# A change to a kernel

A Trainium2 kernel in raw Bass. Each change is traced through the code before it is run; then its result is given, and at the end why.

## The inputs

From the reference program:

~~~python
kernel_name = 'mk_flamingo_gated_d2_seqx_r8_71bb53'
~~~

The reference program's inputs, by name, type and shape:

~~~text
x: float32 [16, 64, 512]
ctx_1024: float32 [16, 64, 128]
_lenS2: int32 [16]
mask_SxS2_ff0: float32 [64, 64]
g_xattn: float32 [2]
g_ffn: float32 [2]
L0_xattn_L_sy: float32 [64, 64]
L0_xattn_L_gy_w: float32 [64, 128]
L0_xattn_L_gy_b: float32 [64]
L0_xattn_L_yy_w: float32 [512, 64]
L0_xattn_L_yy_b: float32 [512]
L0_xattn_L_ys: float32 [256, 512]
L0_xattn_L_ss: float32 [256, 64]
L0_xattn_L_gs_w: float32 [256, 128]
L0_xattn_L_gs_b: float32 [256]
L0_xattn_Wa_s: float32 [64, 64]
L0_xattn_Wa_h: float32 [64, 128]
L0_xattn_ba: float32 [64]
L0_xattn_conv_w: float32 [10, 1, 101]
L0_xattn_Wa_f: float32 [64, 10]
L0_xattn_va: float32 [64]
L0_ffn_gate_w: float32 [16, 512]
L0_ffn_bias: float32 [16]
L0_ffn_Wg: float32 [16, 256, 512]
L0_ffn_Wu: float32 [16, 256, 512]
L0_ffn_Wd: float32 [16, 512, 256]
L0_ffn_Sg: float32 [256, 512]
L0_ffn_Su: float32 [256, 512]
L0_ffn_Sd: float32 [512, 256]
L1_ffn_gate_w: float32 [16, 512]
L1_ffn_w_gate_up: float32 [16, 256, 512]
L1_ffn_w_down: float32 [16, 512, 128]
L1_ffn_shared_w_gate_up: float32 [1024, 512]
L1_ffn_shared_w_down: float32 [512, 512]
~~~

## The kernel

This version passes the check below. Parts that the changes do not touch are left out, as marked.

~~~python
from contextlib import ExitStack
import numpy as np
import concourse.bass as bass
from concourse import mybir
ALU = mybir.AluOpType
ACT = mybir.ActivationFunctionType
AX = mybir.AxisListType
F32 = mybir.dt.float32
F16 = mybir.dt.float16
BF16 = mybir.dt.bfloat16
I32 = mybir.dt.int32
U32 = mybir.dt.uint32
P = 128
B, L, H = 16, 64, 512
T, D, HS = 64, 128, 64
A, FCH, KW = 64, 10, 101
NTOK = B * L
NT = NTOK // P
HC = H // P
PAD = 13
KWP = KW + 2 * PAD
NU = T // 2
GROUPS = [(0, 12), (12, 18), (18, 32)]
CHUNKS = [(0, 6), (6, 12), (12, 18), (18, 25), (25, 32)]
E = 16
G, R, HD = 8, 4, 16
EPS = 1e-5
PSCALE = 1024.0
class Moe:
    def __init__(self, tag, inter, top, shared):
        self.tag, self.I, self.K, self.shared = tag, inter, top, shared
        self.IC = inter // P
        self.NB = NTOK * top // P + E - 1
        assert self.NB % 4 == 3
class Turn:
    def __init__(self, j, c):
        self.j, self.c = j, c
        self.par, self.slot = c % 2, c % 4
        self.n = 4 * j + c
        self.h = 2 * j + c // 2
        self.q = j + c // 4
    def next(self, d=1):
        return Turn(self.j, self.c + d)
MOES = [Moe("f0", 256, 4, 1), Moe("f1", 128, 2, 2)]
NEG = -1e30
# ... lines 46 to 68 left out
def build(nc, a, out, stage):
    _, where = constants()
    with ExitStack() as ctx:
        def sb(name, shape, dt=F32):
            return ctx.enter_context(nc.sbuf_tensor(name, shape, dt))
        def ps(name, shape=(P, 512)):
            return ctx.enter_context(nc.psum_tensor(name, list(shape), F32))
        def sem(name):
            return ctx.enter_context(nc.semaphore(name))
        bank = [ps(f"bank{i}") for i in range(8)]
        const = sb("const", [P, sum(n for _, n in where.values())])
        def cn(name, rows=P):
            at, n = where[name]
            return const[0:rows, at:at + n]
        ident = cn("ident")
        xres = sb("xres", [P, NT, H])
# ... lines 85 to 90 left out
        gates_g = sb("gates_g", [P, 4])
        ctxT = sb("ctxT", [D, T, B])
        ctxP = sb("ctxP", [P, 8, D])
        lens_i = sb("lens_i", [B, 1], I32)
        lens_f = sb("lens_f", [B, 1])
        maskb = sb("maskb", [B, T])
        lys = sb("lys", [P, HC, 4 * HS])
        lss = sb("lss", [HS, 4 * HS])
        lgs = sb("lgs", [D, 4 * HS])
        gsb = sb("gsb", [HS, 4])
        wasT = sb("wasT", [HS, 2, A])
        wahT = sb("wahT", [D, A])
        bacol = sb("bacol", [P, 1])
        convp = sb("convp", [FCH, KWP])
        wafT = sb("wafT", [FCH, A])
        va2 = sb("va2", [P, 2])
        lgyT = sb("lgyT", [D, HS])
        lsyT = sb("lsyT", [HS, HS])
        gyb = sb("gyb", [HS, 1])
        yyT = sb("yyT", [HS + 1, H])
        comb = sb("comb", [P, A])
        region = sb("region", [P, 3 * 4096])
        tr_f = region[:, 4096:8192]
        toep_w = region[:, 0:4096]
        toepA = toep_w[:, 0:2048].bitcast(BF16)
        toepB = toep_w[:, 2048:4096].bitcast(BF16)
        ctx3 = sb("ctx3", [P, 3, 8 * D], BF16)
        ctxr = sb("ctxr", [P, 8 * D])
        comb_d = nc.dram_tensor("comb_d", [P + T, A], F32).ap()
        enc = sb("enc", [P, NU * B])
        pre = region[0:HS, 8192:12288].rearrange("p (l g b) -> p l g b", l=L, g=4)
        ghist = sb("ghist", [D, L, B])
        shist = sb("shist", [HS, L + 1, B])
# ... lines 124 to 153 left out
        NYG = 8
        yrow = [hidT[:, i // 2, (i % 2) * H:(i % 2 + 1) * H] for i in range(NYG)]
        NBM = MOES[0].NB
        KM = MOES[0].K
# ... lines 158 to 192 left out
        hd = [nc.dram_tensor(f"hid_d{m}", [NTOK, H], F32).ap() for m in range(2)]
        yd = [nc.dram_tensor(f"y_d{m}", [mo.NB * P, H], F32).ap() for m, mo in enumerate(MOES)]
        amask = sb("amask", [P, T])
        ctxD = sb("ctxD", [P, B, D])
        qb = [sb(f"qb{i}", [P, R * L]) for i in range(2)]
# ... lines 198 to 201 left out
        ap_ = [encloc, pact]
        aT = [x[:, :].rearrange("p (c t) -> p c t", c=4) for x in (enc, th)]
        arec = [sb(f"arec{i}", [P, P]) for i in range(2)]
        attT = region[:, 8192:12288].rearrange("p (r t) -> p r t", r=R)
        def loc(u0, u1):
            n = max(n for n in range(3) if u0 >= GROUPS[n][0])
            return bank[(0, 1, 7)[n]][:, (u0 - GROUPS[n][0]) * B:(u1 - GROUPS[n][0]) * B]
        SW, RO, EB, AT, GT, RG = bank[4][:, 256:256 + B], bank[2], bank[3], bank[4], bank[5], bank[6]
        def gate(g):
            return RO[0:HS, 0:B] if g == 3 else RG[0:HS, g * B:(g + 1) * B]
        names = """x_in w_in dchain achain  rstd_rdy hid_rdy tr_rdy tr_used pre_mm pre_used toep_mm comb_rdy comb_st toep_in toep_hi toep_rest ctx_hi ctx_rest
        enc_mm enc_used w_ready init_rdy loc_rdy sw_rdy pact_rdy th_rdy al_rdy eb_rdy nmax_rdy p_rdy r_rdy at_rdy ae_rdy
        alT_rdy gt_rdy gT_rdy rg_rdy tg_rdy c2_rdy tc_rdy s_rdy prebuf_rdy ghist_rdy shist_rdy pb_free
        yg_mm yg_rdy y_mm x1_rdy out_done stat_rdy
        qkv_rdy as_mm  smx_rdy am_rdy aexp_rdy at_mm aT_rdy ao_mm ao_used attb_mm att_x""".split()
        for mo in MOES:
            names += [f"{mo.tag}_{n}" for n in """hid_st logit_mm  act_done exp_in route_oh pos_mm  hot_rdy hot_mm
            list_rdy eb_rdy w_in0 w_in1 w_in2 w_in3 xg_in0 xg_in1 xt_mm xt_rdy h_mm th_rdy  z_rdy zt_mm zt_rdy o_mm ob_rdy ob_st0 ob_st1
            sw_in sh_mm sh_th sh_z sh_zt sh_ztr sh_o sh_x yg_in0 yg_in1 yg_in2 yg_in3 yg_in4 yg_in5 yg_in6 yg_in7 yg_used""".split()]
        s = {n: sem(n) for n in names}
        block = ctx.enter_context(nc.Block())
        WLOADS = [(const[:, :], a["const"]), (ctxT[:, :, :], a["ctxT"]), (ctxP[:, :, :], a["ctxP"]), (lens_i[:, :], a["lens"]),
                  (lys[:, :, :], a["lysT"]), (lss[:, :], a["lssT"]), (lgs[:, :], a["lgsT"]), (gsb[:, :], a["gsb"]),
                  (wasT[:, 0, :], a["wasT"]), (wasT[:, 1, :], a["wasT"]), (wahT[:, :], a["wahT"]), (bacol[0:A, :], a["ba"]),
                  (bacol[A:P, :], a["ba"]), (wafT[:, :], a["wafT"]),
                  (lgyT[:, :], a["lgyT"]), (lsyT[:, :], a["lsyT"]), (gyb[:, :], a["gyb"]), (yyT[:, :], a["yyT"]),
                  (gates_g[:, :], a["gg"]), (gw[:, :, :, :], a["gw"]), (bias0[:, :], a["bias0"]),
                  (amask[0:T, :], a["amask"]), (amask[T:P, :], a["amask"]),
                  (ctxD[0:T, :, :], a["ctxD"]), (ctxD[T:P, :, :], a["ctxD"])]
        NW = len(WLOADS) + 3
        @block.sync
        def _(sp):
            for i in range(NT):
                sp.dma_start(xres[:, i, :], a["x"][i * P:(i + 1) * P, :]).then_inc(s["x_in"], 16)
            for dst, src in WLOADS:
                sp.dma_start(dst, src).then_inc(s["w_in"], 16)
            sp.wait_ge(s["init_rdy"], 1)
            sp.dma_start(convp[:, PAD:PAD + KW], a["convw"]).then_inc(s["w_in"], 16)
            sp.dma_start(va2[0:A, 1:2], a["va"]).then_inc(s["w_in"], 16)
            sp.dma_start(va2[A:P, 0:1], a["va"]).then_inc(s["w_in"], 16)
            sp.wait_ge(s["comb_rdy"], 1)
            sp.dma_start(comb_d[0:KWP, :], comb[0:KWP, :]).then_inc(s["comb_st"], 16)
            sp.wait_ge(s["comb_st"], 16)
            windows = bass.AP(comb_d.tensor, 0, [[A, T], [1, T * A]])
            for half in range(2):
                sp.dma_start(tr_f[half * T:(half + 1) * T, :], windows).then_inc(s["toep_in"], 16)
            def mixture(m):
                mo = MOES[m]
                q = lambda n: s[f"{mo.tag}_{n}"]
                for h in range(mo.shared):
                    if m == 0:
                        sp.wait_ge(s["yg_mm"], 1)
                    else:
                        sp.wait_ge(s["f0_o_mm"], 4 + MOES[0].NB)
                    sp.dma_start(wbuf1[h][:, :, :], a[f"s1_{m}"][h]).then_inc(q("sw_in"), 16)
                    sp.dma_start(wbuf2[h][:, :, :], a[f"s2_{m}"][h]).then_inc(q("sw_in"), 16)
                for i in range(NT):
                    sp.wait_ge(s["hid_rdy"], (2 * m + 1) * NT + i + 1)
                    sp.dma_start(hd[m][i * P:(i + 1) * P, :], hid[:, i, :]).then_inc(q("hid_st"), 16)
                sp.wait_ge(q("eb_rdy"), 1)
                sp.wait_ge(q("sh_o"), NT * mo.shared)
                def weights(b):
                    sp.wait_ge(q("o_mm"), b.n + 1)
                    e = sp.value_load(ebi[0:1, bass.ds(b.n, 1)], min_val=0, max_val=E - 1)
                    sp.dma_start(wbuf1[b.slot][:, :, 0:2 * mo.I], a[f"w1_{m}"][bass.ds(e, 1)].rearrange("x p c n -> (x p) c n")).then_inc(q(f"w_in{b.slot}"), 16)
                    sp.dma_start(wbuf2[b.slot][:, 0:mo.IC, :], a[f"w2_{m}"][bass.ds(e, 1)].rearrange("x p c n -> (x p) c n")).then_inc(q(f"w_in{b.slot}"), 16)
                def store(b):
                    sp.wait_ge(q("ob_rdy"), b.n + 2)
                    sp.dma_start(yd[m][bass.ds(b.n * P, P), :], ob[b.par][:, :]).then_inc(q(f"ob_st{b.par}"), 16)
                def step(b, more=True):
                    if more:
                        weights(b.next(3))
                    store(b)
                for c_ in range(3):
                    weights(Turn(0, c_))
                step(Turn(0, 0))
                with sp.Fori(0, (mo.NB - 7) // 4) as j:
                    for c_ in range(1, 5):
                        step(Turn(j, c_))
                for n in range(mo.NB - 6, mo.NB):
                    step(Turn(0, n), more=n + 3 < mo.NB)
            mixture(0)
            mixture(1)
            for i in range(NT):
                sp.wait_ge(s["f1_yg_used"], MOES[1].K * (i + 1))
                sp.dma_start(out[i * P:(i + 1) * P, :], xres[:, i, :]).then_inc(s["out_done"], 16)
            sp.wait_ge(s["out_done"], 16 * NT)
        @block.vector
        def _(v):
            ch = [0]
            def link(ins):
                ch[0] += 1
                ins.then_inc(s["dchain"], 1)
                v.wait_ge(s["dchain"], ch[0])
            v.memset(convp[:, :], 0.0)
            link(v.memset(va2[:, :], 0.0))
# ... lines 298 to 301 left out
            link(v.memset(yg[HS:HS + 1, :], 1.0))
            v.memset(prebuf[:, 0, 0:1], 0.0).then_inc(s["init_rdy"], 1)
            v.memset(ae[:, :, :], 0.0).then_inc(s["alT_rdy"], 1)
            v.memset(prebuf[:, 1, 0:1], 0.0).then_inc(s["s_rdy"], 1)
            def layernorm_stats():
                for i in range(NT):
                    ins = v.bn_stats(stats[:, i, :], xres[:, i, :])
                link(ins)
                for i in range(NT):
                    ins = v.bn_aggr(mv[:, i, :], stats[:, i, :])
                link(ins)
                v.tensor_scalar(vareps[:, :], mv[:, :, 1], EPS, None, ALU.add).then_inc(s["stat_rdy"], 1)
            def layernorm_apply(n):
                v.wait_ge(s["rstd_rdy"], n)
                if n >= 3:
                    v.wait_ge(s["f0_hid_st"], 16 * NT)
                for i in range(NT):
                    src, dst = xres[:, i, :], hid[:, i, :]
                    if n == 3:
                        src = src.rearrange("p (g r d) -> p g r d", g=G, r=R)
                        dst = dst.rearrange("p (r g d) -> p g r d", g=G, r=R)
                    v.tensor_scalar(dst, src, mv[:, i, 0:1], rstd[:, i:i + 1], ALU.subtract,
                                    ALU.mult).then_inc(s["hid_rdy"], 1)
            def transposed(n):
                for i in range(NT):
                    v.wait_ge(s["tr_rdy"], (n - 1) * NT + i + 1)
                    src = bank[i % 2][:, :].rearrange("p (c t) -> p c t", c=HC)
                    if n == 3:
                        dst = hidT[:, :, :].rearrange("p c t -> p (c t)").rearrange(
                            "p (b c l) -> p c l b", b=B, c=HC)[:, :, i * 8:(i + 1) * 8, :]
                        for c in range(HC):
                            ins = v.tensor_copy(dst[:, c], src[:, c].rearrange("p (l b) -> p l b", b=B))
                        ins.then_inc(s["tr_used"], 1)
                    else:
                        v.tensor_copy(hidT[:, :, i * P:(i + 1) * P], src).then_inc(s["tr_used"], 1)
            v.wait_ge(s["x_in"], 16 * NT)
            layernorm_stats()
            layernorm_apply(1)
            transposed(1)
            v.wait_ge(s["w_in"], 16 * NW)
            v.tensor_scalar(wasT[:, :, :], wasT[:, :, :], 0.5, None, ALU.mult)
            v.tensor_scalar(lsyT[:, :], lsyT[:, :], 0.5, None, ALU.mult)
            v.tensor_scalar(lgs[:, 2 * HS:3 * HS], lgs[:, 2 * HS:3 * HS], 2.0, None, ALU.mult)
            v.tensor_copy(lens_f[:, :], lens_i[:, :])
            for g in (0, 1, 3):
                v.tensor_scalar(lss[:, g * HS:(g + 1) * HS], lss[:, g * HS:(g + 1) * HS], 0.5, None, ALU.mult)
            link(v.memset(nmax[:, :], 0.0))
            v.tensor_scalar(maskb[:, :], cn("tcount", B), lens_f[:, 0:1], NEG, ALU.is_ge, ALU.mult).then_inc(s["w_ready"], 1)
            for n in range(8):
                g, hf = n // 2, n % 2
                v.wait_ge(s["pre_mm"], n + 1)
                v.tensor_scalar(pre[:, hf * 32:(hf + 1) * 32, g, :],
                                bank[n % 2][0:HS, :].rearrange("p (l b) -> p l b", b=B), gsb[:, g:g + 1],
                                2.0 if g == 2 else 1.0, ALU.add, ALU.mult).then_inc(s["pre_used"], 1)
            v.wait_ge(s["enc_mm"], 1)
            v.tensor_scalar(enc[:, :], bank[2][:, :], bacol[:, 0:1], None, ALU.add).then_inc(s["enc_used"], 1)
            v.wait_ge(s["toep_mm"], 1)
            v.tensor_scalar(comb[0:KWP, :], bank[3][0:KWP, 0:A], 1.0 / PSCALE, None, ALU.mult).then_inc(s["comb_rdy"], 1)
            cflat = ctxP[:, :, :].rearrange("p j d -> p (j d)")
            v.tensor_scalar(cflat, cflat, 1.0 / PSCALE, None, ALU.mult).then_inc(s["ctx_rest"], 1)
            v.wait_ge(s["ctx_hi"], 1)
            v.tensor_tensor(ctxr[:, :], cflat, ctx3[:, 0, :], ALU.subtract).then_inc(s["ctx_rest"], 1)
            v.wait_ge(s["ctx_hi"], 2)
            v.tensor_tensor(ctx3[:, 2, :], ctxr[:, :], ctx3[:, 1, :], ALU.subtract).then_inc(s["ctx_rest"], 1)
            v.wait_ge(s["toep_hi"], 1)
            v.tensor_tensor(tr_f[T:P, :], tr_f[T:P, :], toepA[T:P, :], ALU.subtract).then_inc(s["toep_rest"], 1)
            v.wait_ge(s["toep_hi"], 2)
            v.tensor_tensor(toepB[T:P, :], tr_f[T:P, :], toepA[T:P, :], ALU.subtract).then_inc(s["toep_rest"], 1)
            def encoder_location(n):
                u0, u1 = GROUPS[n]
                return v.tensor_tensor(encloc[:, u0 * B:u1 * B], enc[:, u0 * B:u1 * B], loc(u0, u1), ALU.add)
            v.wait_ge(s["loc_rdy"], 2)
            link(encoder_location(0))
            link(encoder_location(1))
            base = ch[0]
            UB = GROUPS[2][0]
            PER = 5
            with v.Fori(0, L) as l:
                k = [0]
                def clink(ins):
                    k[0] += 1
                    ins.then_inc(s["dchain"], 1)
                    v.wait_ge(s["dchain"], base + l * PER + k[0])
                v.wait_ge(s["sw_rdy"], l + 1)
                for n, (u0, u1) in enumerate(CHUNKS):
                    if u0 == UB:
                        v.wait_ge(s["loc_rdy"], 3 * l + 3)
                        clink(encoder_location(2))
                    sl = slice(u0 * B, u1 * B)
                    v.tensor_tensor(pact[:, sl].rearrange("p (u b) -> p u b", b=B),
                                    encloc[:, sl].rearrange("p (u b) -> p u b", b=B),
                                    SW.unsqueeze(1).broadcast_to([P, u1 - u0, B]), ALU.add).then_inc(s["pact_rdy"], 1)
                v.wait_ge(s["eb_rdy"], l + 1)
                v.tensor_reduce(nmax[:, :], EB[0:B, 0:T], AX.X, ALU.max, negate=True).then_inc(s["nmax_rdy"], 1)
                v.wait_ge(s["p_rdy"], l + 1)
                clink(v.reciprocal(rinv[:, :], psum_e[:, :]))
                v.tensor_scalar(pn[0:B, :].rearrange("p (r t) -> p r t", r=2), prob[:, :].unsqueeze(1).broadcast_to([B, 2, T]),
                                rinv[:, 0:1], PSCALE, ALU.mult, ALU.mult).then_inc(s["r_rdy"], 1)
                v.wait_ge(s["at_rdy"], l + 1)
                v.tensor_copy(al2[:, 0, :], AT[:, 0:B]).then_inc(s["al_rdy"], 1)
                halves = [(slice(h * T, (h + 1) * T), slice(h * 8, (h + 1) * 8)) for h in range(2)]
                for r_, b_ in halves:
                    v.tensor_copy(ae[r_, 0, b_], AT[r_, b_])
# ... lines 405 to 407 left out
                ins.then_inc(s["ae_rdy"], 1)
                v.tensor_tensor(al2[:, 1, :], AT[:, 0:B], al2[:, 0, :], ALU.subtract).then_inc(s["al_rdy"], 1)
                v.wait_ge(s["gt_rdy"], l + 1)
                v.wait_ge(s["ghist_rdy"], l + 1)
# ... lines 412 to 434 left out
            def route(m):
                mo = MOES[m]
                K, NB, NK = mo.K, mo.NB, NT * mo.K
# ... lines 438 to 444 left out
                else:
# ... lines 446 to 448 left out
                    v.tensor_tensor(sc2[:, :, :], lg, smax[:, :].unsqueeze(2).broadcast_to([P, NT, E]),
                                    ALU.subtract).then_inc(q("exp_in"), 1)
                    v.wait_ge(q("act_done"), 1)
                    link(v.tensor_reduce(wsum[:, :], sc[:, :, :], AX.X, ALU.add))
# ... lines 453 to 488 left out
                link(v.tensor_reduce(ebf[:, 0:NB], ecmp[:, 0:NB, :], AX.X, ALU.add))
                v.tensor_scalar(ebi[:, 0:NB], ebf[:, 0:NB], float(E - 1), None, ALU.min).then_inc(q("eb_rdy"), 1)
                link(v.scalar_tensor_tensor(place[:, :, :], bstart[:, :].unsqueeze(1).broadcast_to([P, NT, E]), float(P),
                                            cum[:, :, :], ALU.mult, ALU.add))
# ... lines 493 to 515 left out
            def shared(m):
                mo = MOES[m]
                q = lambda n: s[f"{mo.tag}_{n}"]
                N = NT * mo.shared
                def inner(n):
                    p_ = n % 2
                    hb = bank[p_]
                    v.wait_ge(q("sh_th"), n + 1)
                    link(v.scalar_tensor_tensor(ga[p_][:, :], gth[p_][:, :], 1.0, hb[:, 0:256], ALU.add, ALU.mult))
                    v.tensor_tensor(zb[p_][:, :], ga[p_][:, :], hb[:, 256:512], ALU.mult).then_inc(q("sh_z"), 1)
                def outer(n):
                    p_ = n % 2
                    v.wait_ge(q("sh_zt"), n + 1)
                    v.tensor_copy(zT[p_][:, :, :], bank[2][:, 0:256].rearrange("p (c t) -> p c t", c=2)).then_inc(q("sh_ztr"), 1)
                    v.wait_ge(q("sh_o"), n + 1)
                    i = n % NT
                    if n >= NT:
                        v.wait_ge(q("sh_x"), n - NT + 1)
                    v.scalar_tensor_tensor(xres[:, i, :], bank[3 + p_][:, :], halfg[:, 2 + m:3 + m], xres[:, i, :],
                                           ALU.mult, ALU.add).then_inc(q("sh_x"), 1)
# ... lines 536 to 540 left out
            def experts(m):
                mo = MOES[m]
                I, IC = mo.I, mo.IC
                q = lambda n: s[f"{mo.tag}_{n}"]
                base = ch[0]
                def inner(b):
                    v.wait_ge(q("th_rdy"), b.n + 1)
                    v.scalar_tensor_tensor(ga[b.par][:, 0:I], gth[b.par][:, 0:I], 1.0, bank[2 + b.par][:, 0:I], ALU.add,
                                           ALU.mult).then_inc(s["dchain"], 1)
                    v.wait_ge(s["dchain"], base + 1 + b.n)
                    v.tensor_tensor(zb[b.par][:, 0:I], ga[b.par][:, 0:I], bank[2 + b.par][:, I:2 * I], ALU.mult).then_inc(q("z_rdy"), 1)
                def outer(b):
                    v.wait_ge(q("zt_mm"), b.n + 1)
                    v.tensor_copy(zT[b.par][:, 0:IC, :], bank[4][:, 0:I].rearrange("p (c t) -> p c t", c=IC)).then_inc(q("zt_rdy"), 1)
                def step(b, first=False):
                    if not first:
                        outer(b.next(-1))
                    inner(b)
# ... lines 559 to 579 left out
            def attention():
                base = ch[0]
                def scores(n, par):
                    v.wait_ge(s["as_mm"], n + 1)
                    v.wait_ge(s["aexp_rdy"], n + 1)
                    sb_ = bank[par][:, :].rearrange("p (g t) -> p g t", g=G)
                    v.tensor_tensor(sm[par][:, :, :], sb_, amask[:, :].unsqueeze(1).broadcast_to([P, G, T]),
                                    ALU.add).then_inc(s["smx_rdy"], 1)
                    v.wait_ge(s["smx_rdy"], n + 1)
                    v.tensor_reduce(amax[par][:, :], sm[par][:, :, :], AX.X, ALU.max).then_inc(s["dchain"], 1)
                    v.wait_ge(s["dchain"], base + 1 + n)
                    v.tensor_tensor(sm[par][:, :, :], sm[par][:, :, :], amax[par][:, :].unsqueeze(2).broadcast_to([P, G, T]),
                                    ALU.subtract).then_inc(s["am_rdy"], 1)
                def norm(n, par, b, rp):
                    v.wait_ge(s["ao_mm"], n + 5)
                    v.reciprocal(arec[par][:, :], bank[4 + par][:, P:2 * P]).then_inc(s["ao_used"], 1)
                    v.wait_ge(s["ao_used"], 2 * n + 5)
                    dst = attT[:, :, :].rearrange("p r (l b) -> p b r l", b=B)[:, bass.ds(b, 1), 2 * rp:2 * rp + 2, :]
                    v.tensor_tensor(dst, bank[4 + par][:, 0:P].rearrange("p (x r l) -> p x r l", x=1, r=2),
                                    arec[par][:, :].rearrange("p (x r l) -> p x r l", x=1, r=2), ALU.mult).then_inc(s["ao_used"], 1)
                def step(n, q_, b, first=False, last=False):
                    if not last:
                        scores(n, q_ % 2)
                    if not first:
                        norm(n - 2, q_ % 2, b - 1, q_ % 2)
                N = 2 * B
                v.sem_inc(s["ao_used"], 4)
                for n in range(2):
                    step(n, n, 0, first=True)
                with v.Fori(0, (N - 4) // 4) as j:
                    for q_ in range(4):
                        step(4 * j + 2 + q_, q_, 2 * j + 1 + q_ // 2)
                for n in range(N - 2, N + 2):
                    step(n, n, n // 2, last=n >= N)
                ch[0] += N
                for i in range(NT):
# ... lines 616 to 636 left out
            route(1)
            shared(1)
            experts(1)
            combine(1)
        @block.gpsimd
        def _(g):
            def rstds(n):
                g.wait_ge(s["stat_rdy"], n)
                g.tensor_tensor(rstd[:, :], vareps[:, :], cn("half")[:, 0:NT], ALU.pow).then_inc(s["rstd_rdy"], 1)
            g.wait_ge(s["w_in"], 16 * NW)
            rstds(1)
            g.wait_ge(s["pre_used"], 8)
            g.wait_ge(s["init_rdy"], 1)
            g.memset(shist[:, 0, :], 0.0).then_inc(s["shist_rdy"], 1)
            g.memset(ghist[:, 0, :], 0.0).then_inc(s["ghist_rdy"], 1)
            g.wait_ge(s["pb_free"], 1)
            g.tensor_copy(prebuf[:, :, :], pre[:, 0, :, :]).then_inc(s["prebuf_rdy"], 1)
            def keep(l):
                g.wait_ge(s["gT_rdy"], l + 1)
                g.tensor_copy(ghist[:, l, :], gT[:, :]).then_inc(s["ghist_rdy"], 1)
                g.wait_ge(s["s_rdy"], l + 2)
                g.tensor_copy(shist[:, l + 1, :], s2[:, :]).then_inc(s["shist_rdy"], 1)
            with g.Fori(0, L - 1) as l:
                g.wait_ge(s["pb_free"], l + 2)
                g.tensor_copy(prebuf[:, :, :], pre[:, l + 1, :, :]).then_inc(s["prebuf_rdy"], 1)
                keep(l)
            keep(L - 1)
            def gathers(m):
                mo = MOES[m]
                q = lambda n: s[f"{mo.tag}_{n}"]
                g.wait_ge(q("list_rdy"), 1)
                g.wait_ge(q("hid_st"), 16 * NT)
                for b in range(mo.NB):
                    g.wait_ge(q("xt_mm"), b + 1)
                    g.indirect_dma_start(out=xg[b % 2][:, :], out_offset=None, in_=hd[m],
                                         in_offset=bass.IndirectOffsetOnAxis(ap=tli[:, b:b + 1], axis=0)).then_inc(q(f"xg_in{b % 2}"), 16)
                for par in range(2):
                    g.wait_ge(q(f"ob_st{par}"), 16 * (mo.NB // 2 + 2 - par))
                for n in range(NT * mo.K):
                    if n >= NYG:
                        g.wait_ge(q("yg_used"), n - NYG + 1)
                    g.indirect_dma_start(out=yrow[n % NYG][:, :], out_offset=None, in_=yd[m],
                                         in_offset=bass.IndirectOffsetOnAxis(ap=sloti[:, n:n + 1], axis=0)).then_inc(q(f"yg_in{n % NYG}"), 16)
            def attention_operands():
                g.wait_ge(s["tr_used"], 3 * NT)
                qT = hidT[:, :, :].rearrange("p c t -> p (c t)").rearrange("p (b x) -> p b x", b=B)
                def batch(b, par):
                    g.wait_ge(s["ao_mm"], 2 * b + 2)
                    g.tensor_copy(qb[par][:, :], qT[:, bass.ds(b, 1), :].rearrange("p x y -> p (x y)"))
                    g.tensor_tensor(kb[par][:, :, :], ctxT[:, :, bass.ds(b, 1)].rearrange("p t x -> p x t").broadcast_to([P, G, T]),
                                    cn("gmask").unsqueeze(2).broadcast_to([P, G, T]), ALU.mult)
                    g.tensor_tensor(vb[par][:, :], ctxD[:, bass.ds(b, 1), :].rearrange("p x y -> p (x y)"), cn("vmask"),
                                    ALU.mult).then_inc(s["qkv_rdy"], 1)
                with g.Fori(0, B // 2) as j:
                    batch(2 * j, 0)
                    batch(2 * j + 1, 1)
            rstds(2)
            gathers(0)
            rstds(3)
            attention_operands()
            rstds(4)
            gathers(1)
        @block.scalar
        def _(c):
            c.preload_act_table(ACT.Tanh)
            c.wait_ge(s["w_in"], 16 * NW)
            c.activation(gates_g[:, :], gates_g[:, :], ACT.Tanh).then_inc(s["achain"], 1)
            c.wait_ge(s["ctx_rest"], 1)
            c.copy(ctx3[:, 0, :], ctxP[:, :, :].rearrange("p j d -> p (j d)")).then_inc(s["ctx_hi"], 1)
            c.wait_ge(s["ctx_rest"], 2)
            c.copy(ctx3[:, 1, :], ctxr[:, :]).then_inc(s["ctx_hi"], 1)
            c.wait_ge(s["toep_in"], 32)
            c.copy(toepA[:, :], tr_f[:, :]).then_inc(s["toep_hi"], 1)
            c.wait_ge(s["toep_rest"], 1)
            c.copy(toepA[T:P, :], tr_f[T:P, :]).then_inc(s["toep_hi"], 1)
            with c.Fori(0, L) as l:
                for n, (u0, u1) in enumerate(CHUNKS):
                    c.wait_ge(s["pact_rdy"], 5 * l + n + 1)
                    c.activation(th[:, u0 * B:u1 * B], pact[:, u0 * B:u1 * B], ACT.Tanh).then_inc(s["th_rdy"], 1)
                c.wait_ge(s["nmax_rdy"], l + 1)
                c.activation(prob[:, :], EB[0:B, 0:T], ACT.Exp, bias=nmax[:, 0:1],
                             accum_out=psum_e[:, :]).then_inc(s["p_rdy"], 1)
# ... lines 719 to 729 left out
            def mixture(m):
                mo = MOES[m]
                I = mo.I
                q = lambda n: s[f"{mo.tag}_{n}"]
                lg = bank[6][:, 0:NT * E].rearrange("p (i e) -> p i e", e=E)
                if m == 0:
                    c.wait_ge(q("logit_mm"), 1)
                    c.activation(sc[:, :, :], lg, ACT.Tanh, scale=0.5).then_inc(q("act_done"), 1)
                else:
                    c.wait_ge(q("exp_in"), 1)
                    c.activation(sc[:, :, :], sc2[:, :, :], ACT.Exp).then_inc(q("act_done"), 1)
                for n in range(NT * mo.shared):
                    c.wait_ge(q("sh_mm"), n + 1)
                    if n >= 2:
                        c.wait_ge(q("sh_z"), n - 1)
                    c.activation(gth[n % 2][:, :], bank[n % 2][:, 0:256], ACT.Tanh, scale=0.5).then_inc(q("sh_th"), 1)
                def turned(b):
                    c.wait_ge(q("xt_mm"), b.n + 3)
                    c.copy(xgT[b.par][:, :, :], bank[b.par][:, :].rearrange("p (c t) -> p c t", c=HC)).then_inc(q("xt_rdy"), 1)
                def inner(b):
                    c.wait_ge(q("h_mm"), b.n + 1)
                    c.activation(gth[b.par][:, 0:I], bank[2 + b.par][:, 0:I], ACT.Tanh, scale=0.5).then_inc(q("th_rdy"), 1)
                def out_(b):
                    c.wait_ge(q("o_mm"), b.n + 5)
                    c.wait_ge(q(f"ob_st{b.par}"), 16 * (b.h + 1))
                    c.mul(ob[b.par][:, :], bank[5][:, :], 0.5).then_inc(q("ob_rdy"), 1)
                def step(b, first=False, last=False):
                    if not last:
                        turned(b.next())
                    if not first:
                        out_(b.next(-1))
                    inner(b)
                for par in range(2):
                    c.sem_inc(q(f"ob_st{par}"), 16)
                c.sem_inc(q("ob_rdy"), 1)
                turned(Turn(0, 0))
                step(Turn(0, 0), first=True)
                with c.Fori(0, (mo.NB - 3) // 4) as j:
                    for c_ in range(1, 5):
                        step(Turn(j, c_))
                step(Turn(0, mo.NB - 2))
                step(Turn(0, mo.NB - 1), last=True)
                out_(Turn(0, mo.NB - 1))
            def attention():
                def probs(n, par):
                    c.wait_ge(s["am_rdy"], n + 1)
                    c.activation(ap_[par][:, :], sm[par][:, :, :].rearrange("p g t -> p (g t)"), ACT.Exp).then_inc(s["aexp_rdy"], 1)
                def turned(n, par):
                    c.wait_ge(s["at_mm"], n + 1)
                    c.copy(aT[par][:, :, :], bank[2 + par][:, :].rearrange("p (c t) -> p c t", c=4)).then_inc(s["aT_rdy"], 1)
                def step(n, q_, first=False, last=False):
                    if not last:
                        probs(n, q_ % 2)
                    if not first:
                        turned(n - 1, (q_ + 1) % 2)
                N = 2 * B
# ... lines 786 to 797 left out
        def _(t):
            def turn_hidden(n):
                for i in range(NT):
                    t.wait_ge(s["hid_rdy"], (n - 1) * NT + i + 1)
                    if i >= 2:
                        t.wait_ge(s["tr_used"], (n - 1) * NT + i - 1)
                    for c in range(HC):
                        ins = t.transpose(bank[i % 2][:, c * P:(c + 1) * P], hid[:, i, c * P:(c + 1) * P], ident)
                    ins.then_inc(s["tr_rdy"], 1)
            t.wait_ge(s["w_in"], 16 * NW)
            turn_hidden(1)
            t.wait_ge(s["w_ready"], 1)
            t.wait_ge(s["tr_used"], NT)
            for n in range(8):
                gi, hf = n // 2, n % 2
                if n >= 2:
                    t.wait_ge(s["pre_used"], n - 1)
                for c in range(HC):
                    ins = t.matmul(bank[n % 2][0:HS, :], lys[:, c, gi * HS:(gi + 1) * HS],
                                   hidT[:, c, hf * 512:(hf + 1) * 512], start=(c == 0), stop=(c == HC - 1))
                ins.then_inc(s["pre_mm"], 1)
            for t2 in range(2):
                ins = t.matmul(bank[2][t2 * A:(t2 + 1) * A, :], wahT[:, :], ctxT[:, 1 - t2:T:2, :], start=True, stop=True)
            ins.then_inc(s["enc_mm"], 1)
            t.matmul(bank[3][0:KWP, 0:A], convp[:, :], wafT[:, :], start=True, stop=True).then_inc(s["toep_mm"], 1)
            t.wait_ge(s["pre_used"], 8)
            t.wait_ge(s["enc_used"], 1)
            t.wait_ge(s["comb_rdy"], 1)
            t.wait_ge(s["ctx_rest"], 3)
            t.wait_ge(s["toep_rest"], 2)
            t.transpose(bank[7][0:B, 0:B], ident[0:B, 0:B], ident[0:B, 0:B]).then_inc(s["pb_free"], 1)
            FIRST = [u0 for u0, _ in GROUPS]
            def locations(us, parts=3, first=0):
                for u in us:
                    w = slice((NU - 1 - u) * P, (NU - u) * P)
                    dst = loc(u, u + 1)
                    if first == 0:
                        t.matmul(dst, toepA[:, w], al2[:, 0, :], start=(u in FIRST), stop=False)
                        ins = t.matmul(dst, toepB[T:P, w], al2[T:P, 0, :], start=False, stop=False)
                    if parts == 3:
                        ins = t.matmul(dst, toepA[:, w], al2[:, 1, :], start=False, stop=(u + 1 in FIRST or u == NU - 1))
                return ins
            U0, U2 = 9, 27
# ... lines 841 to 845 left out
            with t.Fori(0, L) as l:
                t.wait_ge(s["prebuf_rdy"], l + 1)
                t.wait_ge(s["s_rdy"], l + 1)
                t.matmul(SW, wasT[:, :, :].rearrange("p r a -> p (r a)"), s2[:, :], start=True,
                         stop=True).then_inc(s["sw_rdy"], 1)
                locations(range(U2, NU)).then_inc(s["loc_rdy"], 1)
                t.matmul(EB[0:B, 0:T], ident[0:B, 0:B], maskb[:, :], start=True, stop=False)
                for n, (u0, u1) in enumerate(CHUNKS):
                    t.wait_ge(s["th_rdy"], 5 * l + n + 1)
# ... lines 855 to 885 left out
            for n in range(2):
                t.matmul(bank[2 + n][0:HS, :], lgyT[:, :], ghist[:, n * 32:(n + 1) * 32, :], start=True, stop=False)
                t.matmul(bank[2 + n][0:HS, :], lsyT[:, :], shist[:, n * 32:(n + 1) * 32, :], start=False,
                         stop=True).then_inc(s["yg_mm"], 1)
            for i in range(NT):
                t.wait_ge(s["yg_rdy"], i // 4 + 1)
                if i >= 2:
                    t.wait_ge(s["x1_rdy"], i - 1)
                t.matmul(bank[i % 2][:, :], yg[:, i * P:(i + 1) * P], yyT[:, :], start=True, stop=True).then_inc(s["y_mm"], 1)
            def mixture(m):
                mo = MOES[m]
                I, IC, K, NB = mo.I, mo.IC, mo.K, mo.NB
                q = lambda n: s[f"{mo.tag}_{n}"]
                t.wait_ge(s["tr_used"], (2 * m + 2) * NT)
                for i in range(NT):
                    for c in range(HC):
# ... lines 902 to 904 left out
                def sh_in(n):
                    h, i, p_ = n // NT, n % NT, n % 2
                    t.wait_ge(q("sw_in"), 32 * mo.shared)
                    if n >= 2:
                        t.wait_ge(q("sh_z"), n - 1)
                    for c in range(HC):
                        ins = t.matmul(bank[p_][:, :], hidT[:, c, i * P:(i + 1) * P], wbuf1[h][:, c, :], start=(c == 0),
                                       stop=(c == HC - 1))
                    ins.then_inc(q("sh_mm"), 1)
                def sh_turn(n):
                    t.wait_ge(q("sh_z"), n + 1)
                    if n >= 1:
                        t.wait_ge(q("sh_ztr"), n)
                    for c in range(2):
                        ins = t.transpose(bank[2][:, c * P:(c + 1) * P], zb[n % 2][:, c * P:(c + 1) * P], ident)
                    ins.then_inc(q("sh_zt"), 1)
                def sh_out(n):
                    t.wait_ge(q("sh_ztr"), n + 1)
                    if n >= 2:
                        t.wait_ge(q("sh_x"), n - 1)
                    for c in range(2):
                        ins = t.matmul(bank[3 + n % 2][:, :], zT[n % 2][:, c, :], wbuf2[n // NT][:, c, :], start=(c == 0),
                                       stop=(c == 1))
                    ins.then_inc(q("sh_o"), 1)
                t.wait_ge(q("route_oh"), 1)
                rhs = msum[:, :, :].rearrange("p i e -> p (i e)")
                t.matmul(bank[7][:, 0:NT * E], cn("before"), rhs, start=True, stop=True)
                t.matmul(bank[7][:, NT * E:2 * NT * E], cn("ones"), rhs, start=True, stop=True).then_inc(q("pos_mm"), 1)
                for n in range(NT * K):
                    t.wait_ge(q("hot_rdy"), n + 1)
                    t.matmul(bank[6][:, 0:2 * NB], lowhot[n % 4][:, :], highhot[n % 4][:, :, 0:NB], start=(n == 0),
                             stop=(n == NT * K - 1)).then_inc(q("hot_mm"), 1)
                N = NT * mo.shared
# ... lines 938 to 944 left out
                def turn(b):
                    t.wait_ge(q(f"xg_in{b.par}"), 16 * (b.h + 1))
                    for c in range(HC):
                        ins = t.transpose(bank[b.par][:, c * P:(c + 1) * P], xg[b.par][:, c * P:(c + 1) * P], ident)
                    ins.then_inc(q("xt_mm"), 1)
                def inner(b):
                    t.wait_ge(q(f"w_in{b.slot}"), 32 * (b.q + 1))
                    t.wait_ge(q("xt_rdy"), b.n + 1)
                    for c in range(HC):
                        ins = t.matmul(bank[2 + b.par][:, 0:2 * I], xgT[b.par][:, c, :], wbuf1[b.slot][:, c, 0:2 * I], start=(c == 0),
                                       stop=(c == HC - 1))
                    ins.then_inc(q("h_mm"), 1)
                def zturn(b):
                    t.wait_ge(q("z_rdy"), b.n + 1)
                    for c in range(IC):
                        ins = t.transpose(bank[4][:, c * P:(c + 1) * P], zb[b.par][:, c * P:(c + 1) * P], ident)
                    ins.then_inc(q("zt_mm"), 1)
                def outer(b):
                    t.wait_ge(q("zt_rdy"), b.n + 1)
                    t.wait_ge(q("ob_rdy"), b.n + 1)
                    for c in range(IC):
                        ins = t.matmul(bank[5][:, :], zT[b.par][:, c, :], wbuf2[b.slot][:, c, :], start=(c == 0), stop=(c == IC - 1))
                    ins.then_inc(q("o_mm"), 1)
                def step(b, first=False, last=False):
                    if not last:
                        turn(b.next())
                    if not first:
                        zturn(b.next(-1))
                    inner(b)
                    if not first:
                        outer(b.next(-1))
# ... lines 976 to 986 left out
            def attention():
                def scores(n, par, bpar, b, rp):
                    t.wait_ge(s["qkv_rdy"], b + 1)
                    t.matmul(bank[par][:, :], qb[bpar][:, rp * P:(rp + 1) * P], kb[bpar][:, :, :], start=True,
                             stop=True).then_inc(s["as_mm"], 1)
                def turn(n, par):
                    t.wait_ge(s["aexp_rdy"], n + 3)
                    for c in range(4):
                        ins = t.transpose(bank[2 + par][:, c * P:(c + 1) * P], ap_[par][:, c * P:(c + 1) * P], ident)
                    ins.then_inc(s["at_mm"], 1)
                def values(n, par, bpar):
                    t.wait_ge(s["aT_rdy"], n + 1)
                    t.wait_ge(s["ao_used"], 2 * n + 2)
                    for c in range(4):
                        t.matmul(bank[4 + par][32 * c:32 * c + 32, 0:P], vb[bpar][:, 32 * c:32 * c + 32], aT[par][:, c, :],
                                 start=True, stop=True)
                    for c in range(4):
                        ins = t.matmul(bank[4 + par][32 * c:32 * c + 32, P:2 * P], cn("vmask")[:, 0:32], aT[par][:, c, :],
                                       start=True, stop=True)
                    ins.then_inc(s["ao_mm"], 1)
                def step(n, q_, b, bq, scr=True, trn=True, val=True):
                    if scr:
                        scores(n, q_ % 2, bq % 2, b, q_ % 2)
                    if trn:
                        turn(n - 1, (q_ + 1) % 2)
                    if val:
                        values(n - 2, q_ % 2, (bq + 1) % 2)
                N = 2 * B
                t.sem_inc(s["ao_mm"], 4)
                t.wait_ge(s["tr_used"], 3 * NT)
                for n in range(2):
                    step(n, n, 0, 0, trn=n >= 1, val=False)
# ... lines 1019 to 1036 left out
def up_layout(w):
    n, rows, _ = w.shape
    return w.reshape(n, rows, HC, P).transpose(0, 3, 2, 1)
def down_layout(w):
    n, _, inner = w.shape
    return w.reshape(n, H, inner // P, P).transpose(0, 3, 2, 1)
def kernel(**inp):
# ... lines 1044 to 1083 left out
    aps = {k: nc.dram_tensor("in_" + k, list(x.shape), mybir.dt.from_np(x.dtype), kind="ExternalInput").ap()
           for k, x in arrays.items()}
    out = nc.dram_tensor("out_0", [NTOK, H], F32, kind="ExternalOutput").ap()
# ... lines 1087 to 1090 left out
~~~

## The check

Each version is built for the chip and then run in the instruction-level simulator with its race detector on. The run must end, and the outputs must be finite and agree with the reference within bounds. A version can fail by a data race, a semaphore race, a deadlock, NaN or inf, wrong values, a read of memory that it has not written, or a refusal by the build. The simulator fills memory that was never written with NaN and refuses most reads of bytes that still belong to an earlier tile.

## Change 1, to the kernel above

~~~diff
--- before.py
+++ after.py
@@ -97,7 +97,7 @@
         lys = sb("lys", [P, HC, 4 * HS])
         lss = sb("lss", [HS, 4 * HS])
         lgs = sb("lgs", [D, 4 * HS])
-        gsb = sb("gsb", [HS, 4])
+        gsb = sb("gsb", [P, 4])
         wasT = sb("wasT", [HS, 2, A])
         wahT = sb("wahT", [D, A])
         bacol = sb("bacol", [P, 1])
@@ -209,7 +209,7 @@
         SW, RO, EB, AT, GT, RG = bank[4][:, 256:256 + B], bank[2], bank[3], bank[4], bank[5], bank[6]
         def gate(g):
             return RO[0:HS, 0:B] if g == 3 else RG[0:HS, g * B:(g + 1) * B]
-        names = """x_in w_in dchain achain  rstd_rdy hid_rdy tr_rdy tr_used pre_mm pre_used toep_mm comb_rdy comb_st toep_in toep_hi toep_rest ctx_hi ctx_rest
+        names = """x_in e_in w_in l_in dchain achain  rstd_rdy hid_rdy tr_rdy tr_used pre_mm pre_used toep_mm comb_rdy comb_st toep_in toep_hi toep_rest ctx_hi ctx_rest
         enc_mm enc_used w_ready init_rdy loc_rdy sw_rdy pact_rdy th_rdy al_rdy eb_rdy nmax_rdy p_rdy r_rdy at_rdy ae_rdy
         alT_rdy gt_rdy gT_rdy rg_rdy tg_rdy c2_rdy tc_rdy s_rdy prebuf_rdy ghist_rdy shist_rdy pb_free
         yg_mm yg_rdy y_mm x1_rdy out_done stat_rdy
@@ -220,31 +220,36 @@
             sw_in sh_mm sh_th sh_z sh_zt sh_ztr sh_o sh_x yg_in0 yg_in1 yg_in2 yg_in3 yg_in4 yg_in5 yg_in6 yg_in7 yg_used""".split()]
         s = {n: sem(n) for n in names}
         block = ctx.enter_context(nc.Block())
-        WLOADS = [(const[:, :], a["const"]), (ctxT[:, :, :], a["ctxT"]), (ctxP[:, :, :], a["ctxP"]), (lens_i[:, :], a["lens"]),
-                  (lys[:, :, :], a["lysT"]), (lss[:, :], a["lssT"]), (lgs[:, :], a["lgsT"]), (gsb[:, :], a["gsb"]),
-                  (wasT[:, 0, :], a["wasT"]), (wasT[:, 1, :], a["wasT"]), (wahT[:, :], a["wahT"]), (bacol[0:A, :], a["ba"]),
-                  (bacol[A:P, :], a["ba"]), (wafT[:, :], a["wafT"]),
+        ELOADS = [(const[:, :], a["const"]), (ctxT[:, :, :], a["ctxT"]), (wahT[:, :], a["wahT"]), (bacol[0:A, :], a["ba"]),
+                  (bacol[A:P, :], a["ba"]), (wafT[:, :], a["wafT"]), (convp[:, PAD:PAD + KW], a["convw"])]
+        WLOADS = [(gsb[0:HS, :], a["gsb"]), (gsb[HS:P, :], a["gsb"]), (lys[:, :, :], a["lysT"]), (ctxP[:, :, :], a["ctxP"]),
+                  (lens_i[:, :], a["lens"]), (lss[:, :], a["lssT"]), (lgs[:, :], a["lgsT"]),
+                  (wasT[:, 0, :], a["wasT"]), (wasT[:, 1, :], a["wasT"]),
                   (lgyT[:, :], a["lgyT"]), (lsyT[:, :], a["lsyT"]), (gyb[:, :], a["gyb"]), (yyT[:, :], a["yyT"]),
                   (gates_g[:, :], a["gg"]), (gw[:, :, :, :], a["gw"]), (bias0[:, :], a["bias0"]),
-                  (amask[0:T, :], a["amask"]), (amask[T:P, :], a["amask"]),
+                  (va2[0:A, 1:2], a["va"]), (va2[A:P, 0:1], a["va"])]
+        LLOADS = [(amask[0:T, :], a["amask"]), (amask[T:P, :], a["amask"]),
                   (ctxD[0:T, :, :], a["ctxD"]), (ctxD[T:P, :, :], a["ctxD"])]
-        NW = len(WLOADS) + 3
+        NE, NW, NL = len(ELOADS), len(WLOADS), len(LLOADS)
         @block.sync
         def _(sp):
+            for dst, src in ELOADS[:-1]:
+                sp.dma_start(dst, src).then_inc(s["e_in"], 16)
+            sp.wait_ge(s["init_rdy"], 1)
+            dst, src = ELOADS[-1]
+            sp.dma_start(dst, src).then_inc(s["e_in"], 16)
             for i in range(NT):
                 sp.dma_start(xres[:, i, :], a["x"][i * P:(i + 1) * P, :]).then_inc(s["x_in"], 16)
             for dst, src in WLOADS:
                 sp.dma_start(dst, src).then_inc(s["w_in"], 16)
-            sp.wait_ge(s["init_rdy"], 1)
-            sp.dma_start(convp[:, PAD:PAD + KW], a["convw"]).then_inc(s["w_in"], 16)
-            sp.dma_start(va2[0:A, 1:2], a["va"]).then_inc(s["w_in"], 16)
-            sp.dma_start(va2[A:P, 0:1], a["va"]).then_inc(s["w_in"], 16)
             sp.wait_ge(s["comb_rdy"], 1)
             sp.dma_start(comb_d[0:KWP, :], comb[0:KWP, :]).then_inc(s["comb_st"], 16)
             sp.wait_ge(s["comb_st"], 16)
             windows = bass.AP(comb_d.tensor, 0, [[A, T], [1, T * A]])
             for half in range(2):
                 sp.dma_start(tr_f[half * T:(half + 1) * T, :], windows).then_inc(s["toep_in"], 16)
+            for dst, src in LLOADS:
+                sp.dma_start(dst, src).then_inc(s["l_in"], 16)
             def mixture(m):
                 mo = MOES[m]
                 q = lambda n: s[f"{mo.tag}_{n}"]
@@ -334,6 +339,11 @@
                         ins.then_inc(s["tr_used"], 1)
                     else:
                         v.tensor_copy(hidT[:, :, i * P:(i + 1) * P], src).then_inc(s["tr_used"], 1)
+            v.wait_ge(s["e_in"], 16 * NE)
+            v.wait_ge(s["toep_mm"], 1)
+            v.tensor_scalar(comb[0:KWP, :], bank[3][0:KWP, 0:A], 1.0 / PSCALE, None, ALU.mult).then_inc(s["comb_rdy"], 1)
+            v.wait_ge(s["enc_mm"], 1)
+            v.tensor_scalar(enc[:, :], bank[2][:, :], bacol[:, 0:1], None, ALU.add).then_inc(s["enc_used"], 1)
             v.wait_ge(s["x_in"], 16 * NT)
             layernorm_stats()
             layernorm_apply(1)
@@ -347,26 +357,27 @@
                 v.tensor_scalar(lss[:, g * HS:(g + 1) * HS], lss[:, g * HS:(g + 1) * HS], 0.5, None, ALU.mult)
             link(v.memset(nmax[:, :], 0.0))
             v.tensor_scalar(maskb[:, :], cn("tcount", B), lens_f[:, 0:1], NEG, ALU.is_ge, ALU.mult).then_inc(s["w_ready"], 1)
-            for n in range(8):
-                g, hf = n // 2, n % 2
-                v.wait_ge(s["pre_mm"], n + 1)
-                v.tensor_scalar(pre[:, hf * 32:(hf + 1) * 32, g, :],
-                                bank[n % 2][0:HS, :].rearrange("p (l b) -> p l b", b=B), gsb[:, g:g + 1],
-                                2.0 if g == 2 else 1.0, ALU.add, ALU.mult).then_inc(s["pre_used"], 1)
-            v.wait_ge(s["enc_mm"], 1)
-            v.tensor_scalar(enc[:, :], bank[2][:, :], bacol[:, 0:1], None, ALU.add).then_inc(s["enc_used"], 1)
-            v.wait_ge(s["toep_mm"], 1)
-            v.tensor_scalar(comb[0:KWP, :], bank[3][0:KWP, 0:A], 1.0 / PSCALE, None, ALU.mult).then_inc(s["comb_rdy"], 1)
             cflat = ctxP[:, :, :].rearrange("p j d -> p (j d)")
             v.tensor_scalar(cflat, cflat, 1.0 / PSCALE, None, ALU.mult).then_inc(s["ctx_rest"], 1)
+            v.wait_ge(s["toep_hi"], 1)
+            v.tensor_tensor(tr_f[T:P, :], tr_f[T:P, :], toepA[T:P, :], ALU.subtract).then_inc(s["toep_rest"], 1)
             v.wait_ge(s["ctx_hi"], 1)
             v.tensor_tensor(ctxr[:, :], cflat, ctx3[:, 0, :], ALU.subtract).then_inc(s["ctx_rest"], 1)
-            v.wait_ge(s["ctx_hi"], 2)
-            v.tensor_tensor(ctx3[:, 2, :], ctxr[:, :], ctx3[:, 1, :], ALU.subtract).then_inc(s["ctx_rest"], 1)
-            v.wait_ge(s["toep_hi"], 1)
-            v.tensor_tensor(tr_f[T:P, :], tr_f[T:P, :], toepA[T:P, :], ALU.subtract).then_inc(s["toep_rest"], 1)
-            v.wait_ge(s["toep_hi"], 2)
-            v.tensor_tensor(toepB[T:P, :], tr_f[T:P, :], toepA[T:P, :], ALU.subtract).then_inc(s["toep_rest"], 1)
+            for n in range(4):
+                gp, hf = n // 2, n % 2
+                v.wait_ge(s["pre_mm"], n + 1)
+                for h in range(2):
+                    g, rows = 2 * gp + h, slice(h * HS, (h + 1) * HS)
+                    ins = v.tensor_scalar(pre[:, hf * 32:(hf + 1) * 32, g, :],
+                                          bank[4 + n][rows, :].rearrange("p (l b) -> p l b", b=B), gsb[rows, g:g + 1],
+                                          2.0 if g == 2 else 1.0, ALU.add, ALU.mult)
+                ins.then_inc(s["pre_used"], 1)
+                if n == 0:
+                    v.wait_ge(s["ctx_hi"], 2)
+                    v.tensor_tensor(ctx3[:, 2, :], ctxr[:, :], ctx3[:, 1, :], ALU.subtract).then_inc(s["ctx_rest"], 1)
+                if n == 1:
+                    v.wait_ge(s["toep_hi"], 2)
+                    v.tensor_tensor(toepB[T:P, :], tr_f[T:P, :], toepA[T:P, :], ALU.subtract).then_inc(s["toep_rest"], 1)
             def encoder_location(n):
                 u0, u1 = GROUPS[n]
                 return v.tensor_tensor(encloc[:, u0 * B:u1 * B], enc[:, u0 * B:u1 * B], loc(u0, u1), ALU.add)
@@ -603,6 +614,7 @@
                     if not first:
                         norm(n - 2, q_ % 2, b - 1, q_ % 2)
                 N = 2 * B
+                v.wait_ge(s["l_in"], 16 * NL)
                 v.sem_inc(s["ao_used"], 4)
                 for n in range(2):
                     step(n, n, 0, first=True)
@@ -643,9 +655,9 @@
             def rstds(n):
                 g.wait_ge(s["stat_rdy"], n)
                 g.tensor_tensor(rstd[:, :], vareps[:, :], cn("half")[:, 0:NT], ALU.pow).then_inc(s["rstd_rdy"], 1)
-            g.wait_ge(s["w_in"], 16 * NW)
+            g.wait_ge(s["e_in"], 16 * NE)
             rstds(1)
-            g.wait_ge(s["pre_used"], 8)
+            g.wait_ge(s["pre_used"], 4)
             g.wait_ge(s["init_rdy"], 1)
             g.memset(shist[:, 0, :], 0.0).then_inc(s["shist_rdy"], 1)
             g.memset(ghist[:, 0, :], 0.0).then_inc(s["ghist_rdy"], 1)
@@ -678,6 +690,7 @@
                     g.indirect_dma_start(out=yrow[n % NYG][:, :], out_offset=None, in_=yd[m],
                                          in_offset=bass.IndirectOffsetOnAxis(ap=sloti[:, n:n + 1], axis=0)).then_inc(q(f"yg_in{n % NYG}"), 16)
             def attention_operands():
+                g.wait_ge(s["l_in"], 16 * NL)
                 g.wait_ge(s["tr_used"], 3 * NT)
                 qT = hidT[:, :, :].rearrange("p c t -> p (c t)").rearrange("p (b x) -> p b x", b=B)
                 def batch(b, par):
@@ -804,23 +817,21 @@
                     for c in range(HC):
                         ins = t.transpose(bank[i % 2][:, c * P:(c + 1) * P], hid[:, i, c * P:(c + 1) * P], ident)
                     ins.then_inc(s["tr_rdy"], 1)
-            t.wait_ge(s["w_in"], 16 * NW)
+            t.wait_ge(s["e_in"], 16 * NE)
+            t.matmul(bank[3][0:KWP, 0:A], convp[:, :], wafT[:, :], start=True, stop=True).then_inc(s["toep_mm"], 1)
+            for t2 in range(2):
+                ins = t.matmul(bank[2][t2 * A:(t2 + 1) * A, :], wahT[:, :], ctxT[:, 1 - t2:T:2, :], start=True, stop=True)
+            ins.then_inc(s["enc_mm"], 1)
             turn_hidden(1)
             t.wait_ge(s["w_ready"], 1)
             t.wait_ge(s["tr_used"], NT)
-            for n in range(8):
-                gi, hf = n // 2, n % 2
-                if n >= 2:
-                    t.wait_ge(s["pre_used"], n - 1)
+            for n in range(4):
+                gp, hf = n // 2, n % 2
                 for c in range(HC):
-                    ins = t.matmul(bank[n % 2][0:HS, :], lys[:, c, gi * HS:(gi + 1) * HS],
+                    ins = t.matmul(bank[4 + n][:, :], lys[:, c, gp * 2 * HS:(gp + 1) * 2 * HS],
                                    hidT[:, c, hf * 512:(hf + 1) * 512], start=(c == 0), stop=(c == HC - 1))
                 ins.then_inc(s["pre_mm"], 1)
-            for t2 in range(2):
-                ins = t.matmul(bank[2][t2 * A:(t2 + 1) * A, :], wahT[:, :], ctxT[:, 1 - t2:T:2, :], start=True, stop=True)
-            ins.then_inc(s["enc_mm"], 1)
-            t.matmul(bank[3][0:KWP, 0:A], convp[:, :], wafT[:, :], start=True, stop=True).then_inc(s["toep_mm"], 1)
-            t.wait_ge(s["pre_used"], 8)
+            t.wait_ge(s["pre_used"], 4)
             t.wait_ge(s["enc_used"], 1)
             t.wait_ge(s["comb_rdy"], 1)
             t.wait_ge(s["ctx_rest"], 3)
~~~

### Trace

1. Hunks in order.
- `gsb` grows from `[HS, 4]` to `[P, 4]`: 64 more partitions, the same 16 bytes per partition.
- `names` gains `e_in` and `l_in`.
- The load lists split into ELOADS (7), WLOADS and LLOADS (4), counted as NE, NW and NL. The `convp` load moves to ELOADS, the two `va2` loads to WLOADS. `gsb` is loaded twice.
- sync: ELOADS first, with `init_rdy` awaited before the `convp` load; then x, WLOADS, the `comb_d` round trip, and LLOADS.
- vector: `comb` (bank 3) and `enc` (bank 2) move ahead of the layernorm.
- vector: the eight `pre` evacuations become four pairs on banks 4 to 7. The toeplitz and ctx residual subtractions are reordered and partly moved inside that loop.
- vector attention and gpsimd `attention_operands` wait on `l_in`.
- gpsimd: the first wait becomes `e_in`, and `pre_used` 8 becomes 4.
- tensor: toeplitz and encoder matmuls come first; `pre` matmuls use 128 output partitions in `bank[4 + n]`; `pre_used` 8 becomes 4.
- The scalar stream has no hunk.

2. Load counts. ELOADS holds const, ctxT, wahT, two bacol halves, wafT and convp: 7, so `e_in` reaches 112. Sync issues six, waits `init_rdy` 1, then issues the seventh. Waits are for the full 16 * NE, so partial completion cannot satisfy them. WLOADS holds gsb twice, lys, ctxP, lens, lss, lgs, wasT twice, lgyT, lsyT, gyb, yyT, gg, gw, bias0 and va twice: 18. LLOADS holds 4, so 64. Every entry of the old list, and each of the three late loads, appears in the new lists.

3. Can the `convp` DMA meet the memset? `v.memset(convp[:, :], 0.0)` precedes `link(v.memset(va2[:, :], 0.0))`, and `init_rdy` is incremented by a later vector memset. The Trainium skill describes VectorE's queue as strict FIFO. Sync waits for `init_rdy` before both `convp` and the WLOADS entries that write `va2`. The tensor matmul on `convp` waits `e_in` 112. No printed vector line before `init_rdy` waits on a load, so the early wait on sync does not block the start; lines 298 to 301 are left out.

4. Early `comb` and `enc`. Tensor waits `e_in`, then issues the bank 3 matmul (`toep_mm`) and the two bank 2 matmuls (`enc_mm`). Vector waits `e_in`, `toep_mm`, `enc_mm`. `bacol`, `wafT`, `wahT` and `ctxT` are all in ELOADS. Neither side needs x, and tensor's next use, `turn_hidden(1)`, writes banks 0 and 1. These two operations finish.

5. Who lost a `w_in` wait? Tensor now waits `e_in`, which covers `ident`; its reads of `lys` follow `w_ready`, which vector gives after `v.wait_ge(s["w_in"], 16 * NW)`. Gpsimd's first `rstds` reads const, covered by `e_in`, and `vareps`, covered by `stat_rdy`. The ctxD and amask readers have `l_in`. Nothing printed reads an unawaited load.

6. The reordered residual section on vector, against the unchanged scalar stream. Vector now issues, in order:
- `v.tensor_scalar(cflat, cflat, 1.0 / PSCALE, ...)`: `ctx_rest` becomes 1.
- `v.wait_ge(s["toep_hi"], 1)`.
- the `tr_f` minus `toepA` subtraction: `toep_rest` 1.
- `v.wait_ge(s["ctx_hi"], 1)`, then the `ctxr` subtraction: `ctx_rest` 2.

Scalar issues, in order:
- `c.wait_ge(s["ctx_rest"], 1)`, copy to `ctx3[:, 0, :]`: `ctx_hi` 1.
- `c.wait_ge(s["ctx_rest"], 2)`, copy to `ctx3[:, 1, :]`: `ctx_hi` 2.
- `c.wait_ge(s["toep_in"], 32)`, `c.copy(toepA[:, :], tr_f[:, :])`: `toep_hi` 1.

Does vector's wait for `toep_hi` 1 come before the increment that scalar needs to reach it? Walking the values: after the ctx scaling, `ctx_rest` = 1. Scalar passes its first wait, copies, and `ctx_hi` = 1. Scalar then stands at `ctx_rest` 2. Vector stands at `toep_hi` 1 with `toep_hi` = 0. The instruction that raises `ctx_rest` to 2 is the `ctxr` subtraction, which lies behind vector's wait. The instruction that raises `toep_hi` to 1 is the `toepA` copy, which lies behind scalar's wait. Each stream executes its waits in program order, so neither moves.

7. Can another increment break the circle? The printed `ctx_rest` increments are the three vector lines: the scaling, the `ctxr` subtraction and the `ctx3[:, 2, :]` subtraction. Tensor waits for exactly 3. The printed `toep_hi` increments are the two scalar copies, and vector waits for 1 and 2. There is no left-out span in the scalar stream between `preload_act_table` and these copies. The vector gap at 298 to 301 stands among the initial memsets; an increment of `ctx_rest` there would have let the old scalar copy start before `cflat` was scaled. In the old order vector did the `ctxr` subtraction before waiting on `toep_hi`, so scalar's order was compatible with it then and is not now. `toep_in` reaching 32 does not help, because scalar never gets to that wait.

8. What stalls behind it. Tensor passes `w_ready`, since vector gives it before the scaling. It issues its four `pre` groups without any `pre_used` wait, then stops at `t.wait_ge(s["pre_used"], 4)`. Vector's `pre` loop is behind the blocked wait, so `pre_used` stays 0. Gpsimd stops at its own `pre_used` 4. Sync issues LLOADS and then waits `yg_mm`, which tensor never gives. All five streams stop.

9. Remaining places, for faults that could come earlier. The new `pre` matmul takes `lys[:, c, gp * 256 / 2 ...]`, that is 128 columns at 0 or 128 of 256, and writes 128 by 512 fp32, one whole bank. Step 9's column expression is better stated as `gp * 2 * HS`, so 0 or 128; the finding is the same. Its banks 4 to 7 have no printed earlier user. The evacuation reads PSUM rows 64 to 128 with scalar `gsb[64:128]` and writes `pre` on rows 0 to 64. It has one tensor input, so VectorE's limit of one PSUM tensor input is kept, and `gsb[HS:P]` is loaded by the second WLOADS entry. The early `tr_f` load touches region columns 4096 to 8192, while `pre` uses 8192 to 12288; whether `hid` or `hidT` shares those columns is in lines not shown, and no conflict is asserted.

10. Weighing. The circular wait of step 6 does not depend on timing: every schedule puts vector at `toep_hi` 1 and scalar at `ctx_rest` 2. No earlier certain fault shows in the printed lines; the unseen aliases of `region` are the only earlier possibility. The forecast is a deadlock between vector and scalar before the recurrent loop starts.

Verdict before the run: it deadlocks (chance of passing: 2 in 100).

### Result

The version deadlocked.

~~~text
DeadlockException: Deadlock detected!
simulate(): machine quiescent with 20 timeline(s) still parked — deadlock:
  core 0 I-2187: parked on SemWait { wait: SyncWait { sync_type: semaphore, id: 111, ant_name: Some("pre_used"), wait_mode: sem_ge_imm, wait_value: Some(4), wait_reg: None }, receive_overhead_ns: 8 }
  core 0 I-2804: parked on SemWait { wait: SyncWait { sync_type: semaphore, id: 119, ant_name: Some("ctx_rest"), wait_mode: sem_ge_imm, wait_value: Some(2), wait_reg: None }, receive_overhead_ns: 8 }
  core 0 I-3225: parked on SemWait { wait: SyncWait { sync_type: semaphore, id: 111, ant_name: Some("pre_used"), wait_mode: sem_ge_imm, wait_value: Some(4), wait_reg: None }, receive_overhead_ns: 12 }
  core 0 I-848: parked on SemWait { wait: SyncWait { sync_type: semaphore, id: 116, ant_name: Some("toep_hi"), wait_mode: sem_ge_imm, wait_value: Some(1), wait_reg: None }, receive_overhead_ns: 7 }
[cut]
~~~

## Trying a fix

Step 6 names this circle: I-848, on `toep_hi` 1, is vector's wait, and I-2804, on `ctx_rest` 2, is scalar's. Step 8 explains I-2187 and I-3225 on `pre_used` 4. The message is cut. Scalar must take vector's new order.

~~~diff
--- before.py
+++ after.py
@@ -715,10 +715,10 @@
             c.wait_ge(s["w_in"], 16 * NW)
             c.activation(gates_g[:, :], gates_g[:, :], ACT.Tanh).then_inc(s["achain"], 1)
+            c.wait_ge(s["toep_in"], 32)
+            c.copy(toepA[:, :], tr_f[:, :]).then_inc(s["toep_hi"], 1)
             c.wait_ge(s["ctx_rest"], 1)
             c.copy(ctx3[:, 0, :], ctxP[:, :, :].rearrange("p j d -> p (j d)")).then_inc(s["ctx_hi"], 1)
             c.wait_ge(s["ctx_rest"], 2)
             c.copy(ctx3[:, 1, :], ctxr[:, :]).then_inc(s["ctx_hi"], 1)
-            c.wait_ge(s["toep_in"], 32)
-            c.copy(toepA[:, :], tr_f[:, :]).then_inc(s["toep_hi"], 1)
             c.wait_ge(s["toep_rest"], 1)
             c.copy(toepA[T:P, :], tr_f[T:P, :]).then_inc(s["toep_hi"], 1)
~~~

`toep_in` 32 needs only `comb_rdy` and the sync stores, so scalar raises `toep_hi` to 1 without vector's residuals. Then `ctx_hi` 1, `ctx_rest` 2, `ctx_hi` 2 and `toep_hi` 2 follow in both streams' order, and every count is unchanged. The remaining risk is a second fault that the deadlock hid, above all an alias of `region` in left-out lines meeting the early `tr_f` load. A pass is more likely than not. Chance of passing: 83 in 100.

The patched version passed the check.

The run confirms the cure: both streams now take the paired signals in a compatible order. The patched version was not run on a chip. The cause's "must" is too strong: putting vector's `ctxr` subtraction back ahead of its `toep_hi` wait would also break the circle, but would undo part of the change. The patch also puts the `ctx3[:, 0, :]` copy behind the `comb_d` round trip in scalar's order. "The sync stores" is inexact: the increments that bring `toep_in` to 32 come from sync's two loads into `tr_f`, which follow one store to `comb_d`.

## Why change 1 failed

An engine's waits run in program order, so two streams must not each wait for a signal that stands behind the other's wait; the rule comes from the code. Before the change, vector's `ctxr` subtraction stood ahead of every `toep_hi` wait, which matched scalar's order. A chip would hang too (not run): the Trainium skill's page on debugging hangs lists an unsatisfiable set of semaphore waits as a cause.

The trace in hindsight. Steps 6 and 7 decided it and hold: each signal stands behind the other stream's wait, and no printed increment breaks the circle. Step 8 foresaw the stalls of tensor and gpsimd. Recounted, the load lists are 7, 18 and 4. Step 9 left open whether `hid` or `hidT` shares columns of `region`, in lines not shown, and named no conflict; the patched version does not touch those lines, and its pass shows that the check found no fault there.

To carry over. When waits and signals are reordered in one engine's stream, walk every stream it exchanges semaphores with, even one that the diff leaves alone, and check that no circle arises in which each wait needs a signal that stands behind another wait of the circle.
